# Attention stage: Pool start-up memset ordering and the split probability-times-value matmuls

A Trainium2 kernel in raw Bass, reviewed for correctness before it was run.

## The reference

~~~python
import numpy as np
import jax
import jax.numpy as jnp
def _softmax(x, axis=-1):
    return jax.nn.softmax(x, axis=axis)
def _gelu(x):
    return jax.nn.gelu(x, approximate=True)
def _silu(x):
    return jax.nn.silu(x)
def _sigmoid(x):
    return jax.nn.sigmoid(x)
def _layernorm(x, axis=-1, eps=1e-05):
    m = jnp.mean(x, axis=axis, keepdims=True)
    v = jnp.var(x, axis=axis, keepdims=True)
    return (x - m) / jnp.sqrt(v + eps)
def _scatter_add(tgt, idx, src, axis=0):
    return tgt.at[idx].add(src)
def _segment_sum(src, seg, n):
    return jax.ops.segment_sum(src, seg, n)
kernel_name = 'mk_conv_preact_d2_conv_nchw8_r2_1a1ac5'
def setup_inputs(seed: int=0):
    np.random.seed(seed)
    _w = jnp.asarray
    def _rec_inputs():
        import jax
        import jax.numpy as jnp
        _gk = jax.random.key(seed)
        x = 7.22e-05 + 1 * jax.random.normal(jax.random.fold_in(_gk, 1), (2, 8, 256, 512), jnp.float32)
        return x
    x = _rec_inputs()
    def _L0_conv_setup():
        import jax, jax.numpy as jnp
        import numpy as np
        import math
        B, C, F, W = (2, 8, 256, 512)
        HEADS = 8
        def _mcl(x, Wm, b):
            return jnp.einsum('bcgw,cfg->bcfw', x, Wm) + b[None, :, :, None]
        def _conv(x, w, b, pad):
            y = jax.lax.conv_general_dilated(x, w, window_strides=(1, 1), padding=[(0, 0), (pad, pad)], dimension_numbers=('NCHW', 'OIHW', 'NCHW'))
            return y + b[None, :, None, None]
        def _rope(t):
            d = t.shape[-1]
            seq = t.shape[-2]
            inv_freq = 1.0 / 10000.0 ** (jnp.arange(0, d, 2, dtype=jnp.float32) / d)
            freqs = jnp.arange(seq, dtype=jnp.float32)[:, None] * inv_freq[None, :]
            emb = jnp.repeat(freqs, 2, axis=-1)
            cos, sin = (jnp.cos(emb), jnp.sin(emb))
            tp = t.reshape(t.shape[:-1] + (d // 2, 2))
            rot = jnp.stack([-tp[..., 1], tp[..., 0]], axis=-1).reshape(t.shape)
            return t * cos.astype(t.dtype) + rot * sin.astype(t.dtype)
        key = jax.random.key(seed)
        ks = jax.random.split(key, 18)
        s = 0.02
        d = {'x': jax.random.normal(ks[0], (B, C, F, W), dtype=jnp.float32)}
        names = ['q', 'k', 'v', 'o']
        for i, n in enumerate(names):
            d['W' + n] = jax.random.normal(ks[1 + 4 * i], (C, F, F), dtype=jnp.float32) * s
            d['b' + n] = jnp.zeros((C, F), dtype=jnp.float32)
            kw = 7 if n != 'o' else 1
            d[n + '_conv_w'] = jax.random.normal(ks[2 + 4 * i], (C, C, 1, kw), dtype=jnp.float32) * s
            d[n + '_conv_b'] = jnp.zeros((C,), dtype=jnp.float32)
        return d
    _L0_conv_all = _L0_conv_setup()
    _L0_conv_in = {k: v for k, v in _L0_conv_all.items() if k in ('Wq', 'bq', 'q_conv_w', 'q_conv_b', 'Wk', 'bk', 'k_conv_w', 'k_conv_b', 'Wv', 'bv', 'v_conv_w', 'v_conv_b', 'Wo', 'bo', 'o_conv_w', 'o_conv_b')}
    del _L0_conv_all
    def _L1_conv_setup():
        import jax, jax.numpy as jnp
        import numpy as np
        PI = np.float32(np.pi)
        def compute_maps(height, width, ky, kx, stride=1, dilation=1):
            az = jnp.linspace(-1.0 + 1.0 / width, 1.0 - 1.0 / width, width, dtype=jnp.float32) * PI
            po = jnp.linspace(1.0 / (2 * height), 1.0 - 1.0 / (2 * height), height, dtype=jnp.float32) * PI
            azimuth, polar = jnp.meshgrid(az[::stride], po[::stride], indexing='xy')
            h, w = azimuth.shape
            sin_a, cos_a = (jnp.sin(azimuth), jnp.cos(azimuth))
            sin_p, cos_p = (jnp.sin(polar), jnp.cos(polar))
            axis_z = jnp.stack([sin_p * sin_a, -cos_p, sin_p * cos_a], axis=-1)
            axis_x = jnp.stack([cos_a, jnp.zeros_like(azimuth), -sin_a], axis=-1)
            axis_y = jnp.stack([cos_p * sin_a, sin_p, cos_p * cos_a], axis=-1)
            xv = jnp.arange(kx, dtype=jnp.float32) - kx // 2
            yv = jnp.arange(ky, dtype=jnp.float32) - ky // 2
            xx, yy = jnp.meshgrid(xv, yv, indexing='xy')
            scale = jnp.float32(dilation) * PI / height
            xyz = axis_z[:, :, None, None, :] + axis_x[:, :, None, None, :] * (xx * scale)[None, None, :, :, None] + axis_y[:, :, None, None, :] * (yy * scale)[None, None, :, :, None]
            xyz = xyz.reshape(h, w, ky * kx, 3)
            polar_s = jnp.arctan2(jnp.sqrt(xyz[..., 0] ** 2 + xyz[..., 2] ** 2), -xyz[..., 1])
            azim_s = jnp.arctan2(xyz[..., 0], xyz[..., 2])
            x_coords = (azim_s + PI) / (2 * PI) * width - 0.5
            y_coords = polar_s / PI * height - 0.5
            return (x_coords, y_coords)
        def bilinear_sample(x, gx, gy):
            B, C, H, W = x.shape
            x0f = jnp.floor(gx)
            y0f = jnp.floor(gy)
            wx = gx - x0f
            wy = gy - y0f
            x0 = x0f.astype(jnp.int32)
            y0 = y0f.astype(jnp.int32)
            x1 = x0 + 1
            y1 = y0 + 1
            x0 = jnp.mod(x0, W)
            x1 = jnp.mod(x1, W)
            y0 = jnp.clip(y0, 0, H - 1)
            y1 = jnp.clip(y1, 0, H - 1)
            xf = x.reshape(B, C, H * W)
            def gather(yi, xi):
                idx = (yi * W + xi).reshape(-1)
                return xf[:, :, idx].reshape(B, C, *yi.shape)
            v = gather(y0, x0) * ((1 - wx) * (1 - wy)) + gather(y0, x1) * (wx * (1 - wy)) + gather(y1, x0) * ((1 - wx) * wy) + gather(y1, x1) * (wx * wy)
            return v
        key = jax.random.key(seed)
        k1, k2, k3 = jax.random.split(key, 3)
        B, C, H, W = (2, 8, 256, 512)
        out_c, ky, kx = (8, 3, 3)
        x = jax.random.normal(k1, (B, C, H, W), dtype=jnp.float32)
        weight = jax.random.normal(k2, (out_c, C, ky, kx), dtype=jnp.float32) * 0.1
        bias = jax.random.normal(k3, (out_c,), dtype=jnp.float32) * 0.05
        return {'x': x, 'weight': weight, 'bias': bias}
    _L1_conv_all = _L1_conv_setup()
    _L1_conv_in = {k: v for k, v in _L1_conv_all.items() if k in ('weight', 'bias')}
    del _L1_conv_all
    return {'x': x, 'L0_conv_Wq': _L0_conv_in['Wq'], 'L0_conv_bq': _L0_conv_in['bq'], 'L0_conv_q_conv_w': _L0_conv_in['q_conv_w'], 'L0_conv_q_conv_b': _L0_conv_in['q_conv_b'], 'L0_conv_Wk': _L0_conv_in['Wk'], 'L0_conv_bk': _L0_conv_in['bk'], 'L0_conv_k_conv_w': _L0_conv_in['k_conv_w'], 'L0_conv_k_conv_b': _L0_conv_in['k_conv_b'], 'L0_conv_Wv': _L0_conv_in['Wv'], 'L0_conv_bv': _L0_conv_in['bv'], 'L0_conv_v_conv_w': _L0_conv_in['v_conv_w'], 'L0_conv_v_conv_b': _L0_conv_in['v_conv_b'], 'L0_conv_Wo': _L0_conv_in['Wo'], 'L0_conv_bo': _L0_conv_in['bo'], 'L0_conv_o_conv_w': _L0_conv_in['o_conv_w'], 'L0_conv_o_conv_b': _L0_conv_in['o_conv_b'], 'L1_conv_weight': _L1_conv_in['weight'], 'L1_conv_bias': _L1_conv_in['bias']}
def reference(x, L0_conv_Wq, L0_conv_bq, L0_conv_q_conv_w, L0_conv_q_conv_b, L0_conv_Wk, L0_conv_bk, L0_conv_k_conv_w, L0_conv_k_conv_b, L0_conv_Wv, L0_conv_bv, L0_conv_v_conv_w, L0_conv_v_conv_b, L0_conv_Wo, L0_conv_bo, L0_conv_o_conv_w, L0_conv_o_conv_b, L1_conv_weight, L1_conv_bias):
    import jax
    import jax.numpy as jnp
    def _L0_conv_ref(x, Wq, bq, q_conv_w, q_conv_b, Wk, bk, k_conv_w, k_conv_b, Wv, bv, v_conv_w, v_conv_b, Wo, bo, o_conv_w, o_conv_b):
        import jax, jax.numpy as jnp
        import numpy as np
        import math
        B, C, F, W = (2, 8, 256, 512)
        HEADS = 8
        def _mcl(x, Wm, b):
            return jnp.einsum('bcgw,cfg->bcfw', x, Wm) + b[None, :, :, None]
        def _conv(x, w, b, pad):
            y = jax.lax.conv_general_dilated(x, w, window_strides=(1, 1), padding=[(0, 0), (pad, pad)], dimension_numbers=('NCHW', 'OIHW', 'NCHW'))
            return y + b[None, :, None, None]
        def _rope(t):
            d = t.shape[-1]
            seq = t.shape[-2]
            inv_freq = 1.0 / 10000.0 ** (jnp.arange(0, d, 2, dtype=jnp.float32) / d)
            freqs = jnp.arange(seq, dtype=jnp.float32)[:, None] * inv_freq[None, :]
            emb = jnp.repeat(freqs, 2, axis=-1)
            cos, sin = (jnp.cos(emb), jnp.sin(emb))
            tp = t.reshape(t.shape[:-1] + (d // 2, 2))
            rot = jnp.stack([-tp[..., 1], tp[..., 0]], axis=-1).reshape(t.shape)
            return t * cos.astype(t.dtype) + rot * sin.astype(t.dtype)
        b, c, h, w = x.shape
        dh = h // HEADS
        def split_heads(y):
            return y.transpose(0, 1, 3, 2).reshape(b, c, w, HEADS, dh).transpose(0, 1, 3, 2, 4)
        q = _rope(split_heads(_conv(_mcl(x, Wq, bq), q_conv_w, q_conv_b, 3)))
        k = _rope(split_heads(_conv(_mcl(x, Wk, bk), k_conv_w, k_conv_b, 3)))
        v = split_heads(_conv(_mcl(x, Wv, bv), v_conv_w, v_conv_b, 3))
        qk = jnp.einsum('bceqd,bcekd->bceqk', q.astype(jnp.float32), k.astype(jnp.float32)) / math.sqrt(h)
        a = jax.nn.softmax(qk, axis=-1)
        o = jnp.einsum('bceqk,bcekd->bceqd', a, v.astype(jnp.float32))
        o = o.transpose(0, 1, 3, 2, 4).reshape(b, c, w, h).transpose(0, 1, 3, 2)
        return _conv(_mcl(o, Wo, bo), o_conv_w, o_conv_b, 0)
    def _L1_conv_ref(x, weight, bias):
        import jax, jax.numpy as jnp
        import numpy as np
        PI = np.float32(np.pi)
        def compute_maps(height, width, ky, kx, stride=1, dilation=1):
            az = jnp.linspace(-1.0 + 1.0 / width, 1.0 - 1.0 / width, width, dtype=jnp.float32) * PI
            po = jnp.linspace(1.0 / (2 * height), 1.0 - 1.0 / (2 * height), height, dtype=jnp.float32) * PI
            azimuth, polar = jnp.meshgrid(az[::stride], po[::stride], indexing='xy')
            h, w = azimuth.shape
            sin_a, cos_a = (jnp.sin(azimuth), jnp.cos(azimuth))
            sin_p, cos_p = (jnp.sin(polar), jnp.cos(polar))
            axis_z = jnp.stack([sin_p * sin_a, -cos_p, sin_p * cos_a], axis=-1)
            axis_x = jnp.stack([cos_a, jnp.zeros_like(azimuth), -sin_a], axis=-1)
            axis_y = jnp.stack([cos_p * sin_a, sin_p, cos_p * cos_a], axis=-1)
            xv = jnp.arange(kx, dtype=jnp.float32) - kx // 2
            yv = jnp.arange(ky, dtype=jnp.float32) - ky // 2
            xx, yy = jnp.meshgrid(xv, yv, indexing='xy')
            scale = jnp.float32(dilation) * PI / height
            xyz = axis_z[:, :, None, None, :] + axis_x[:, :, None, None, :] * (xx * scale)[None, None, :, :, None] + axis_y[:, :, None, None, :] * (yy * scale)[None, None, :, :, None]
            xyz = xyz.reshape(h, w, ky * kx, 3)
            polar_s = jnp.arctan2(jnp.sqrt(xyz[..., 0] ** 2 + xyz[..., 2] ** 2), -xyz[..., 1])
            azim_s = jnp.arctan2(xyz[..., 0], xyz[..., 2])
            x_coords = (azim_s + PI) / (2 * PI) * width - 0.5
            y_coords = polar_s / PI * height - 0.5
            return (x_coords, y_coords)
        def bilinear_sample(x, gx, gy):
            B, C, H, W = x.shape
            x0f = jnp.floor(gx)
            y0f = jnp.floor(gy)
            wx = gx - x0f
            wy = gy - y0f
            x0 = x0f.astype(jnp.int32)
            y0 = y0f.astype(jnp.int32)
            x1 = x0 + 1
            y1 = y0 + 1
            x0 = jnp.mod(x0, W)
            x1 = jnp.mod(x1, W)
            y0 = jnp.clip(y0, 0, H - 1)
            y1 = jnp.clip(y1, 0, H - 1)
            xf = x.reshape(B, C, H * W)
            def gather(yi, xi):
                idx = (yi * W + xi).reshape(-1)
                return xf[:, :, idx].reshape(B, C, *yi.shape)
            v = gather(y0, x0) * ((1 - wx) * (1 - wy)) + gather(y0, x1) * (wx * (1 - wy)) + gather(y1, x0) * ((1 - wx) * wy) + gather(y1, x1) * (wx * wy)
            return v
        out_c, in_c, ky, kx = weight.shape
        H, W = (x.shape[-2], x.shape[-1])
        gx, gy = compute_maps(H, W, ky, kx, stride=1, dilation=1)
        v = bilinear_sample(x, gx, gy)
        w = weight.reshape(out_c, in_c, ky * kx)
        y = jnp.einsum('bchwk,ock->bohw', v, w) + bias[None, :, None, None]
        return y
    def _gn(v, G=4, eps=1e-05):
        B_, C_, H_, W_ = v.shape
        g = v.reshape(B_, G, C_ // G, H_, W_)
        m = jnp.mean(g, axis=(2, 3, 4), keepdims=True)
        s = jnp.var(g, axis=(2, 3, 4), keepdims=True)
        return ((g - m) / jnp.sqrt(s + eps)).reshape(v.shape)
    def _ln_c(v, eps=1e-06):
        m = jnp.mean(v, axis=1, keepdims=True)
        s = jnp.var(v, axis=1, keepdims=True)
        return (v - m) / jnp.sqrt(s + eps)
    def _ln_t(v, eps=1e-05):
        m = jnp.mean(v, axis=-1, keepdims=True)
        s = jnp.var(v, axis=-1, keepdims=True)
        return (v - m) / jnp.sqrt(s + eps)
    def _to_tokens(v):
        B_, C_, H_, W_ = v.shape
        return v.reshape(B_, C_, H_ * W_).transpose(0, 2, 1)
    def _from_tokens(t, like):
        B_, C_, H_, W_ = like.shape
        return t.transpose(0, 2, 1).reshape(B_, C_, H_, W_)
    x = x + _L0_conv_ref(_gn(x), L0_conv_Wq, L0_conv_bq, L0_conv_q_conv_w, L0_conv_q_conv_b, L0_conv_Wk, L0_conv_bk, L0_conv_k_conv_w, L0_conv_k_conv_b, L0_conv_Wv, L0_conv_bv, L0_conv_v_conv_w, L0_conv_v_conv_b, L0_conv_Wo, L0_conv_bo, L0_conv_o_conv_w, L0_conv_o_conv_b)
    x = x + _L1_conv_ref(_gn(x), L1_conv_weight, L1_conv_bias)
    return x
_drawn_inputs = setup_inputs
def setup_inputs(seed=0):
    import zlib
    import numpy as np
    out = dict(_drawn_inputs(seed))
    spreads = {'L0_conv_bq': (0.0, 0.8),
     'L0_conv_q_conv_b': (0.0, 0.8),
     'L0_conv_bk': (0.0, 0.8),
     'L0_conv_k_conv_b': (0.0, 0.8),
     'L0_conv_bv': (0.0, 0.8),
     'L0_conv_v_conv_b': (0.0, 0.8),
     'L0_conv_bo': (0.0, 0.8),
     'L0_conv_o_conv_b': (0.0, 0.1)}
    factors = {'L0_conv_Wq': 8.0,
     'L0_conv_q_conv_w': 8.0,
     'L0_conv_Wk': 8.0,
     'L0_conv_k_conv_w': 8.0,
     'L0_conv_Wv': 8.0,
     'L0_conv_v_conv_w': 8.0,
     'L0_conv_Wo': 8.0,
     'L0_conv_o_conv_w': 8.0,
     'L1_conv_bias': 3.633}
    for name, (base, spread) in spreads.items():
        noise = np.random.default_rng([zlib.crc32(name.encode()), seed]).standard_normal(out[name].shape)
        drawn = base * np.exp(spread * noise) if base else spread * noise
        out[name] = jnp.asarray(drawn.astype(out[name].dtype))
    for name, factor in factors.items():
        out[name] = (out[name] * factor).astype(out[name].dtype)
    return out
~~~

## The kernel before

This version failed with a data race:

~~~text
RaceCondition: Serialization hazard (Pool instruction with Q7 core 6 writing SBUF partitions 96-111 then Pool instruction with Q7 core 0 writing SBUF partitions 96-111): the earlier instruction is Pool instruction #52 and engine Pool is only synchronized with Pool instructions through #51 when the current instruction issues; two Q7 cores both reading, or both writing, the same 16 SBUF partitions at the same time can corrupt data and hang the Pool engine (seen on trn2 hardware). Make the Pool engine wait for the earlier instruction's completion before it issues the current one.
Earlier instruction:
I-10501 :  PL Memset out=[dt.float32@wmix_set:[[128, 128], [1, 128]]] mode=Const constant=0  update:S[a_wzero]++1
Current instruction:
I-10502 :  PL Memset out=[dt.bfloat16@a_k0_set+393216:[[4096, 2], [1, 4096]]] mode=Const constant=16256  update:S[a_keys_set]++1
~~~

Parts that the change does not touch are left out, as marked.

~~~python
import math
from contextlib import ExitStack
import numpy as np
import concourse.bass as bass
from concourse import mybir
FP32 = mybir.dt.float32
BF16 = mybir.dt.bfloat16
ALU = mybir.AluOpType
ACT = mybir.ActivationFunctionType
AX = mybir.AxisListType
B, C, F, W = 2, 8, 256, 512
P = 128
HEADS = 8
DH = F // HEADS
GROUPS = 4
CPG = C // GROUPS
FH = F // P
QKV = 3 * F
TAPS = 7
PAD = TAPS // 2
KW = P // C
OW = KW - TAPS + 1
WINDOWS = -(-W // OW)
WPAD = WINDOWS * OW
YROWS = WPAD + 2 * PAD
KR = P // C
OR = KR - 3
BLOCKS = -(-F // OR)
# ... lines 29 to 85 left out
SPHERE_WINDOWS, SPHERE_POLAR, SPHERE_SIDE, SPHERE_CENTRE = sphere_plan()
ENTRIES = SPHERE_SIDE.shape[1] // OR
CHUNK = 32
CHUNKS = -(-ENTRIES // CHUNK)
SPHERE_SIDE, SPHERE_CENTRE = (np.pad(a, ((0, 0), (0, (CHUNKS * CHUNK - ENTRIES) * OR))) for a in (SPHERE_SIDE, SPHERE_CENTRE))
# ... lines 91 to 99 left out
SPHERE_RUNS = sphere_runs()
NEAR = max(abs(s) for blk in SPHERE_WINDOWS for s in blk[3])
POLAR_SLOTS = [(s, r) for blk in SPHERE_POLAR for t in blk[2] for s, r in t]
PAD_L = -min(s for s, _ in POLAR_SLOTS)
PAD_R = max(s for s, _ in POLAR_SLOTS) + 1
TOP = max(r for _, r in POLAR_SLOTS if r < F // 2) + 1
BOTTOM = F - min(r for _, r in POLAR_SLOTS if r >= F // 2)
def rope_tables():
    inv = (np.float32(1.0) / np.float32(10000.0) ** (np.arange(0, DH, 2, dtype=np.float32) / np.float32(DH))).astype(np.float32)
    angle = (np.arange(WPAD, dtype=np.float32)[:, None] * inv[None, :]).astype(np.float32)
    cos = np.repeat(np.cos(angle.astype(np.float64)), 2, -1).T
    sin = np.repeat(np.sin(angle.astype(np.float64)), 2, -1).T
    sin = sin * np.where(np.arange(DH) % 2 == 0, -1.0, 1.0)[:, None]
    scale = 1.0 / math.sqrt(F)
    out = []
    for t in (cos, sin):
        t = np.tile(np.stack([t * scale, t], 1), (P // DH, 1, 1)).reshape(P, 2, 1, 2, WPAD // 2)
# ... lines 117 to 131 left out
def allocators(nc, ctx):
    def sb(name, shape, dt=FP32):
        return ctx.enter_context(nc.sbuf_tensor(name, shape, dt))
    def ps(name, shape):
        return ctx.enter_context(nc.psum_tensor(name, shape, FP32))
    def sem(name):
        return ctx.enter_context(nc.semaphore(name))
# ... lines 139 to 144 left out
def project(nc, T, Y, band, qk_bias, v_bias):
    with ExitStack() as ctx:
        sb, ps, sem = allocators(nc, ctx)
        GT = CPG * FH
# ... lines 149 to 167 left out
        WT = W // P
# ... lines 169 to 191 left out
        EARLY = 2
        ORDER = [(b, g) for g in range(GROUPS) for b in range(B)]
# ... lines 194 to 268 left out
        @block.gpsimd
        def _(pool):
            nc.gpsimd.memset(ones[:], 1.0 / P).then_inc(ones_set, 1)
            nc.gpsimd.memset(zero[:], 0.0).then_inc(zero_set, 1)
            for i in range(C // 2):
                for cc in range(2):
                    pool.wait_ge(wh_done, 2 * i + cc + 1)
                    nc.gpsimd.tensor_tensor(wl[cc][:], w[cc][:], wh[cc][:], ALU.subtract).then_inc(w_split, 1)
                for k in range(EARLY + 2 * i, min(EARLY + 2 * i + 2, len(ORDER))):
                    b, g = ORDER[k]
                    t0 = (b * C + g * CPG) * FH
                    if k == EARLY:
                        pool.wait_ge(x_lo, EARLY)
                    pool.wait_ge(x_hi, k + 1)
                    nc.gpsimd.tensor_tensor(xl[:, t0:t0 + GT, :], x[:, t0:t0 + GT, :], xh[:, t0:t0 + GT, :], ALU.subtract).then_inc(x_lo, 1)
        @block.vector
# ... lines 285 to 329 left out
        def _(pe):
# ... lines 331 to 333 left out
            nc.tensor.matmul(acc[WT - 1][:, 0, 0:B * GROUPS], ones[:], mv[:, :, 0], start=True, stop=True)
            nc.tensor.matmul(acc[WT - 1][:, 0, B * GROUPS:2 * B * GROUPS], ones[:], mv[:, :, 1], start=True, stop=False).then_inc(stat_sums, 1)
            pe.wait_ge(group_stats, B * GROUPS + 2)
            nc.tensor.matmul(acc[WT - 1][:, 0, B * GROUPS:2 * B * GROUPS], ones[:], dev2[:], start=False, stop=True).then_inc(stat_sums, 1)
            with pe.Fori(0, C // 2) as i:
                for cc in range(2):
                    pe.wait_ge(w_split, 2 * i + cc + 1)
                    for b in range(B):
                        pe.wait_ge(x_lo, i * 2 + b + 1)
                        for t in range(WT):
                            n = (i * 2 + cc) * B + b
                            pe.wait_ge(y_ready[t], 1 + n)
                            for half in range(2):
                                cols = slice(half * (QKV // 2), (half + 1) * (QKV // 2))
                                for fh in range(FH):
# ... lines 349 to 351 left out
                                    out = acc[t][:, half, 0:QKV // 2]
                                    nc.tensor.matmul(out, hi, wh[cc][:, fh, cols], start=fh == 0, stop=False)
                                    nc.tensor.matmul(out, hi, wl[cc][:, fh, cols], start=False, stop=False)
                                    last = nc.tensor.matmul(out, lo, wh[cc][:, fh, cols], start=False, stop=fh == FH - 1)
                            last.then_inc(acc_full[cc], 1)
def convolve(nc, T, Y, QK, V, band, qk_bias, v_bias):
    with ExitStack() as ctx:
        sb, ps, sem = allocators(nc, ctx)
        KF = 2 * FH
        SLOTS = 4
        LOADED = 8
        START = LOADED
        RW = WINDOWS // 4
        BR = WINDOWS // RW
        ROUNDS = B * BR
        CW = 2 * RW * OW
        OI = C // 4
        LEAD = 2
# ... lines 370 to 456 left out
        def _(v):
# ... lines 458 to 484 left out
            def low(r, x):
                v.wait_ge(hi_done, item(r, x) + 1)
                v.wait_ge(lo_stored[x], START + 16 * OI * (r - LEAD))
                nc.vector.tensor_tensor(flat(lo[x]), values(r, x), flat(hi[x]), ALU.subtract).then_inc(lo_done, 1)
            def full_round(r, first=False, convolving=True):
                turn(r, 0)
                if not first:
# ... lines 492 to 517 left out
            for r in range(ROUNDS, ROUNDS + LEAD):
                full_round(r, convolving=False)
            add(ROUNDS + LEAD - 1, 1)
            low(ROUNDS + LEAD - 1, 1)
        @block.gpsimd
        def _(pool):
            pool.wait_ge(tables_in, 32)
            def products(r, tables):
                for x in range(2):
                    pool.wait_ge(turn_done, item(r, x) + 1)
                    if not isinstance(r, int) or x == 0:
                        nc.gpsimd.tensor_tensor(values(r, x), values(r, x), tables[0], ALU.mult).then_inc(cos_done, 1)
                    nc.gpsimd.tensor_tensor(flat(turned[x]), flat(turned[x]), tables[1], ALU.mult).then_inc(sin_done, 1)
            for first in range(LEAD, ROUNDS + LEAD, 2):
                half = (first - LEAD) // 2 % 2
                tables = [t[:, half:half + 1].broadcast_to([P, OI, KF * CW]) for t in (cos, sin)]
                if first < ROUNDS:
                    with pool.Fori(first, first + 2) as r:
                        products(r, tables)
                else:
# ... lines 538 to 540 left out
        def _(act):
            LAST = ROUNDS + LEAD - 1
# ... lines 543 to 569 left out
            def store_low(r, x):
                act.wait_ge(lo_done, START + item(r, x) + 1)
                store(r, x, 1, lo, lo_stored)
            def full_round(r, done, first=False, convolving=True):
                if convolving:
                    windows(r, range(0, 4))
# ... lines 576 to 597 left out
            for r in range(ROUNDS, ROUNDS + LEAD):
                full_round(r, ROUNDS * RW, convolving=False)
            high(LAST, 1)
            store_high(LAST, 1)
# ... lines 602 to 605 left out
def attend(nc, T, QK, V, Z, mixing):
    with ExitStack() as ctx:
        sb, ps, sem = allocators(nc, ctx)
        wmix, bmix, group, slot, side, centre, w_side, w_centre = mixing
        QT = W // P
        STEPS = HEADS * QT
        CHANNELS = 2
        UNITS = B * CHANNELS
        ITERATIONS = C // CHANNELS
        DV = DH + 1
        KROWS = 3 * DH
        SHIFTED = KROWS + 2
        PROBS = 4
        SPLITS = 3
# ... lines 620 to 624 left out
        v = [sb(f"a_v{s}", [P, QT, F]) for s in range(2)]
        vp = [sb(f"a_vp{s}", [P, QT * HEADS, DV + DH], BF16) for s in range(2)]
        wo = [sb(f"a_wo{s}", [P, FH, F]) for s in range(CHANNELS)]
        bo = [sb(f"a_bo{s}", [P, FH]) for s in range(CHANNELS)]
        negmax = [sb(f"a_negmax{u}", [P, STEPS]) for u in range(UNITS)]
        maxparts = [sb(f"a_maxparts{u}", [P, 2 * HEADS, QT], BF16) for u in range(UNITS)]
        maxrows = [sb(f"a_maxrows{u}", [2 * HEADS, W], BF16) for u in range(UNITS)]
        vf = [sb(f"a_vf{s}", [P, HEADS, DV]) for s in range(2)]
        prob = [sb(f"a_prob{s}", [P, QT, W]) for s in range(PROBS)]
        ph = [prob[s][:].bitcast(BF16).rearrange("p k (w t) -> p k w t", t=2)[:, :, :, 1] for s in range(PROBS)]
        pl = [sb(f"a_pl{s}", [P, SPLITS, W], BF16) for s in range(PROBS)]
        inverse = [sb(f"a_inverse{s}", [P, QT]) for s in range(2)]
        oT = sb("a_oT", [P, FH, W])
        z = [sb(f"a_z{s}", [P, W]) for s in range(FH)]
        row = [ps(f"a_row{s}", [P, W]) for s in range(2)]
        col = [ps(f"a_col{s}", [P, W]) for s in range(2)]
        mix = [ps(f"a_mix{s}", [P, QT, DV]) for s in range(2)]
        turned = ps("a_turned", [2 * HEADS, W])
        out = ps("a_out", [P, W])
        const_in = sem("a_const_in")
        wzero = sem("a_wzero")
        mixing_in = sem("a_mixing_in")
        ident16_set = sem("a_ident16_set")
        ones_set = sem("a_ones_set")
        keys_set = sem("a_keys_set")
        qk_in = [sem(f"a_qk_in{u}") for u in range(UNITS)]
        max_in = [sem(f"a_max_in{u}") for u in range(UNITS)]
# ... lines 652 to 670 left out
        z_stored = [sem(f"a_z_stored{s}") for s in range(FH)]
        QK_LOADS = 6
        SPLIT = STEPS
        EXP = STEPS + 7
        MIX = EXP + 2 * QT
        NORM = MIX + QT
        TAIL = NORM + (HEADS - 1) * QT + 3
        BODY = UNITS * STEPS
        assert TAIL + 2 * 2 * FH + 2 < BODY
        def pipeline(engine, ops):
            at = [[f for p, f in ops if p == t] for t in range(2 * BODY)]
            for t in range(BODY):
                for f in at[t]:
                    f(0)
            with engine.Fori(0, ITERATIONS - 1) as i:
                for t in range(BODY):
                    for f in at[BODY + t]:
                        f(i)
                    for f in at[t]:
                        f(i + 1)
            for t in range(BODY, 2 * BODY):
                for f in at[t]:
                    f(ITERATIONS - 1)
        def steps(first, emit, kinds=range(QT)):
            return [(STEPS * u + first + t, lambda i, u=u, t=t: emit(i, u, t // QT, t % QT))
                    for u in range(UNITS) for t in range(STEPS) if t % QT in kinds]
        def heads(first, emit):
            return [(STEPS * u + first + QT * h, lambda i, u=u, h=h: emit(i, u, h)) for u in range(UNITS) for h in range(HEADS)]
        def units(first, emit):
            return [(STEPS * u + first, lambda i, u=u: emit(i, u)) for u in range(UNITS)]
        def tails(first, emit, kinds=range(2 * FH)):
            return [(STEPS * u + first + 2 * j, lambda i, u=u, j=j: emit(i, u, j)) for u in range(UNITS) for j in kinds]
        block = ctx.enter_context(nc.Block())
        @block.sync
        def _(sp):
            sp.dma_start(ident[:], T["ident"]).then_inc(const_in, 16)
            def load(i):
                for u in range(UNITS):
                    s, c, unit = u % B, CHANNELS * i + u // B, UNITS * i + u
                    if used(unit - UNITS + 1):
                        sp.wait_ge(col_full, STEPS * (unit - UNITS + 1))
                    src = QK[s, bass.ds(c, 1), :, :, :, 0:W].rearrange("a p k (h d) w -> p k (a d) h w", d=DH)
                    for r, (qpart, kpart) in enumerate(((0, 0), (0, 1), (1, 0))):
                        sp.dma_start(q[u][r * DH:(r + 1) * DH], src[qpart, 0]).then_inc(qk_in[u], 16)
                        sp.dma_start(k[u][r * DH:(r + 1) * DH], src[kpart, 1]).then_inc(qk_in[u], 16)
                    if used(unit - 1):
                        sp.wait_ge(v_lo, unit - 1)
                    sp.dma_start(v[u % 2][:], V[s, bass.ds(c, 1), 0:W].rearrange("a (t p) f -> p (a t) f", p=P)).then_inc(v_in[u % 2], 16)
                    if s == B - 1:
                        if used(unit - UNITS + 1):
                            sp.wait_ge(out_kept, 2 * FH * (unit - UNITS + 1))
                        sp.dma_start(wo[u // B][:], T["w_o"][bass.ds(c, 1)].rearrange("a (h p) f -> p (a h) f", p=P)).then_inc(wo_in[u // B], 16)
                        sp.dma_start(bo[u // B][:], T["b_o"][bass.ds(c, 1)].rearrange("a p h -> p (a h)")).then_inc(wo_in[u // B], 16)
            load(0)
            sp.wait_ge(wzero, 1)
            for r in range(KR):
                sp.dma_start(wmix[r * C:(r + 1) * C, r * C:(r + 1) * C], T["w_mix"]).then_inc(mixing_in, 16)
            sp.dma_start(bmix[:], T["b_mix"].rearrange("(a c) n -> a c n", a=1).broadcast_to([KR, C, 1])).then_inc(mixing_in, 16)
            sp.dma_start(group[:], T["same_group"]).then_inc(mixing_in, 16)
            sp.dma_start(slot[:], T["slot"]).then_inc(mixing_in, 16)
            for kx in range(3):
                for ky in range(3):
                    to = w_centre if kx == 1 else w_side
                    p0 = (ky if kx == 1 else kx // 2 * 3 + ky) * KR
                    sp.dma_start(to[p0:p0 + KR], T["w_sphere"][kx, ky:ky + 1].broadcast_to([KR, C, C])).then_inc(mixing_in, 16)
            sp.dma_start(side[:], T["side"]).then_inc(mixing_in, 16)
            sp.dma_start(centre[:], T["centre"]).then_inc(mixing_in, 16)
            with sp.Fori(1, ITERATIONS) as i:
                load(i)
            sp.wait_ge(mixing_in, 16 * (KR + 2 + 3 + 9))
        @block.tensor
        def _(pe):
            pe.wait_ge(const_in, 16)
            pe.wait_ge(ident16_set, 1)
            def row_scores(i, u, h, qt):
                step = BODY * i + STEPS * u + QT * h + qt
                if h == 0 and qt == 0:
                    pe.wait_ge(qk_in[u], 16 * QK_LOADS * (i + 1))
                if used(step - 1):
                    pe.wait_ge(max_done, step - 1)
                nc.tensor.matmul(row[qt % 2][:], q[u][0:KROWS, h, qt * P:(qt + 1) * P], k[u][0:KROWS, h, :],
                                 start=True, stop=True).then_inc(row_full, 1)
            def turn_max(i, u):
                unit = UNITS * i + u
                pe.wait_ge(max_split, unit + 1)
                if used(unit):
                    pe.wait_ge(max_kept, unit)
                for qt in range(QT):
                    last = nc.tensor.matmul(turned[:, qt * P:(qt + 1) * P], maxparts[u][:, :, qt], ident16[:], start=True, stop=True)
                last.then_inc(max_turned, 1)
            def col_scores(i, u, h, kt):
                step = BODY * i + STEPS * u + QT * h + kt
                if h == 0 and kt == 0:
                    pe.wait_ge(keys_set, UNITS)
                    pe.wait_ge(max_in[u], 16 * (i + 1))
                if used(step - 1):
                    pe.wait_ge(exp_done, step - 1)
                nc.tensor.matmul(col[kt % 2][:], k[u][:, h, kt * P:(kt + 1) * P], q[u][:, h, :],
                                 start=True, stop=True).then_inc(col_full, 1)
            def mix_step(i, u, h, qt):
                head = HEADS * (UNITS * i + u) + h
                if qt == 0:
                    if h == 0:
                        pe.wait_ge(v_lo, UNITS * i + u + 1)
                        pe.wait_ge(v_full, UNITS * i + u + 1)
                    pe.wait_ge(lo_pool, SPLITS * (head + 1))
                    pe.wait_ge(exp_done, QT * (head + 1))
                    if used(head - 1):
                        pe.wait_ge(normed, head - 1)
                at = slice(qt * P, (qt + 1) * P)
                for kt in range(SPLITS):
                    vpart = vp[u % 2][:, kt * HEADS + h, :]
                    nc.tensor.matmul(mix[h % 2][:, qt, :], ph[h % PROBS][:, kt, at], vpart[:, 0:DV], start=kt == 0, stop=False)
                    nc.tensor.matmul(mix[h % 2][:, qt, 0:DH], ph[h % PROBS][:, kt, at], vpart[:, DV:], start=False, stop=False)
                    nc.tensor.matmul(mix[h % 2][:, qt, :], pl[h % PROBS][:, kt, at], vpart[:, 0:DV], start=False, stop=False)
                nc.tensor.matmul(mix[h % 2][:, qt, :], prob[h % PROBS][:, SPLITS, at], vf[u % 2][:, h, :],
                                 start=False, stop=True).then_inc(mixed, 1)
            def tail(i, u, j):
                unit = UNITS * i + u
                if j == 0:
                    pe.wait_ge(normed, HEADS * (unit + 1))
                if used(2 * FH * unit + j):
                    pe.wait_ge(out_kept, 2 * FH * unit + j)
                if j < FH:
                    for qt in range(QT):
                        last = nc.tensor.transpose(out[:, qt * P:(qt + 1) * P], o[u % 2][:, qt, j * P:(j + 1) * P], ident[:])
                else:
                    fo = j - FH
                    if fo == 0:
                        pe.wait_ge(wo_in[u // B], 32 * (i + 1))
                    for fh in range(FH):
                        last = nc.tensor.matmul(out[:], wo[u // B][:, fh, fo * P:(fo + 1) * P], oT[:, fh, :],
                                                start=fh == 0, stop=fh == FH - 1)
                last.then_inc(out_full, 1)
            pipeline(pe, units(SPLIT + 1, turn_max) + steps(EXP, col_scores) + steps(0, row_scores) + steps(MIX, mix_step)
                     + tails(TAIL, tail))
        @block.vector
        def _(ve):
            ve.wait_ge(const_in, 16)
            nc.vector.tensor_copy(ident16[:], ident[:]).then_inc(ident16_set, 1)
            for s in range(2):
                nc.vector.memset(vp[s][:, :, DH:DV], 1.0).then_inc(ones_set, 1)
                nc.vector.memset(vf[s][:, :, DH:DV], 1.0).then_inc(ones_set, 1)
            def row_max(i, u, h, qt):
                step = BODY * i + STEPS * u + QT * h + qt
                ve.wait_ge(row_full, step + 1)
                nc.vector.reduce_max(negmax[u][:, QT * h + qt:QT * h + qt + 1], row[qt % 2][:], AX.X, negate=True).then_inc(max_done, 1)
            def split_max(i, u):
                unit = UNITS * i + u
                high, low = (maxparts[u][:, n * HEADS:(n + 1) * HEADS, :].rearrange("p h t -> p (h t)") for n in range(2))
                ve.wait_ge(max_done, STEPS * (unit + 1))
                nc.vector.tensor_copy(high, negmax[u][:]).then_inc(max_hi, 1)
                ve.wait_ge(max_hi, unit + 1)
                nc.vector.tensor_tensor(low, negmax[u][:], high, ALU.subtract).then_inc(max_split, 1)
            def invert(i, u, h):
                ve.wait_ge(mixed, QT * (HEADS * (UNITS * i + u) + h + 1))
                nc.vector.reciprocal(inverse[h % 2][:].unsqueeze(2), mix[h % 2][:, :, DH:DV]).then_inc(inverted, 1)
            def norm(i, u, h):
                unit, head = UNITS * i + u, HEADS * (UNITS * i + u) + h
                if h == 0 and used(unit - 1):
                    ve.wait_ge(out_full, 2 * FH * (unit - 2) + FH)
                ve.wait_ge(inverted, head + 1)
                nc.vector.tensor_tensor(o[u % 2][:, :, h * DH:(h + 1) * DH], mix[h % 2][:, :, 0:DH],
                                        inverse[h % 2][:].unsqueeze(2).broadcast_to([P, QT, DH]), ALU.mult).then_inc(normed, 1)
            pipeline(ve, steps(0, row_max) + units(SPLIT, split_max) + heads(NORM, invert) + heads(NORM + 1, norm))
        @block.scalar
        def _(act):
            act.wait_ge(ones_set, 4)
            def v_high(i, u):
                unit = UNITS * i + u
                act.wait_ge(v_in[u % 2], 16 * (UNITS // 2 * i + u // 2 + 1))
                if used(unit - 1):
                    act.wait_ge(mixed, STEPS * (unit - 1))
                nc.scalar.activation(vp[u % 2][:, :, 0:DH], v[u % 2][:].rearrange("p t (h d) -> p (t h) d", d=DH), ACT.Copy).then_inc(v_hi, 1)
                nc.scalar.activation(vf[u % 2][:, :, 0:DH], v[u % 2][:, SPLITS, :].rearrange("p (h d) -> p h d", d=DH), ACT.Copy).then_inc(v_full, 1)
            def keep_max(i, u):
                unit = UNITS * i + u
                act.wait_ge(max_turned, unit + 1)
                nc.scalar.activation(maxrows[u][:], turned[:], ACT.Copy).then_inc(max_kept, 1)
            def load_max(i, u):
                act.wait_ge(max_kept, UNITS * i + u + 1)
                act.dma_start(q[u][KROWS:SHIFTED], maxrows[u][:]).then_inc(max_in[u], 16)
            def exp(i, u, h, kt):
                head = HEADS * (UNITS * i + u) + h
                if kt == 0 and used(head - PROBS + 1):
                    act.wait_ge(mixed, QT * (head - PROBS + 1))
                act.wait_ge(col_full, QT * head + kt + 1)
                nc.scalar.activation(prob[h % PROBS][:, kt, :], col[kt % 2][:], ACT.Exp).then_inc(exp_done, 1)
            def keep_out(i, u, j):
                unit = UNITS * i + u
                act.wait_ge(out_full, 2 * FH * unit + j + 1)
                if j < FH:
                    nc.scalar.activation(oT[:, j, :], out[:], ACT.Copy).then_inc(out_kept, 1)
                else:
                    if used(unit):
                        act.wait_ge(z_stored[j - FH], 16 * unit)
                    nc.scalar.activation(z[j - FH][:], out[:], ACT.Identity, bias=bo[u // B][:, j - FH:j - FH + 1]).then_inc(out_kept, 1)
            def store_z(i, u, j):
                unit, fo = UNITS * i + u, j - FH
                act.wait_ge(out_kept, 2 * FH * unit + j + 1)
                act.dma_start(Z[u % B, fo * P:(fo + 1) * P, bass.ds(CHANNELS * i + u // B, 1)].rearrange("f a w -> f (a w)"),
                              z[fo][:]).then_inc(z_stored[fo], 16)
            pipeline(act, units(SPLIT + 2, keep_max) + units(SPLIT + 3, load_max) + units(EXP - 2, v_high) + steps(EXP, exp)
                     + tails(TAIL + 1, keep_out) + tails(TAIL + 2, store_z, kinds=range(FH, 2 * FH)))
            for fo in range(FH):
                act.wait_ge(z_stored[fo], 16 * B * C)
        @block.gpsimd
        def _(pool):
            nc.gpsimd.memset(wmix[:], 0.0).then_inc(wzero, 1)
            for u in range(UNITS):
                nc.gpsimd.memset(k[u][KROWS:SHIFTED], 1.0).then_inc(keys_set, 1)
            def v_low(i, u):
                pool.wait_ge(v_hi, UNITS * i + u + 1)
                nc.gpsimd.tensor_tensor(vp[u % 2][:, :, DV:], v[u % 2][:].rearrange("p t (h d) -> p (t h) d", d=DH),
                                        vp[u % 2][:, :, 0:DH], ALU.subtract).then_inc(v_lo, 1)
            def low_part(i, u, h, kt):
                head = HEADS * (UNITS * i + u) + h
                pool.wait_ge(exp_done, QT * head + kt + 1)
                nc.gpsimd.tensor_tensor(pl[h % PROBS][:, kt, :], prob[h % PROBS][:, kt, :], ph[h % PROBS][:, kt, :],
                                        ALU.subtract).then_inc(lo_pool, 1)
            pipeline(pool, units(EXP - 1, v_low) + steps(EXP + 1, low_part, kinds=range(SPLITS)))
def residual(nc, T, Z, X1, S, mixing, mat_h, mat_l):
    with ExitStack() as ctx:
        sb, ps, sem = allocators(nc, ctx)
        wmix, bmix, group, slot, side, centre, w_side, w_centre = mixing
        NB = F // KR
        U = 4
        TURNS = NB // 2 // U
        START = 2 * U
        z = [sb(f"r_z{s}", [P, 2, W]) for s in range(U)]
        x = [sb(f"r_x{s}", [P, 2, W]) for s in range(U)]
        x1 = [sb(f"r_x1{s}", [P, 2, NEAR + W + NEAR]) for s in range(U)]
        stats = sb("r_stats", [P, B, NB, 6])
        mv = sb("r_mv", [P, B, 2])
        small = sb("r_small", [P, 8, B])
        out = sb("r_out", [P, B, 2])
        l_side = sb("r_l_side", [P, C, P])
        l_centre = sb("r_l_centre", [P, C, P])
        acc = [ps(f"r_acc{s}", [P, W]) for s in range(4)]
        made = [ps(f"r_made{s}", [P, CHUNK * OR]) for s in range(2)]
        sums = ps("r_sums", [P, 2, B])
        KS = 2 * 3 * KR
        KC = 3 * KR
        z_in = [sem(f"r_z_in{s}") for s in range(U)]
        x_in = [sem(f"r_x_in{s}") for s in range(U)]
        acc_full = sem("r_acc_full")
        x1_ready = sem("r_x1_ready")
        wrapped = sem("r_wrapped")
        stats_done = sem("r_stats_done")
        x1_stored = [sem(f"r_x1_stored{s}") for s in range(U)]
        l_ready = sem("r_l_ready")
        made_full = sem("r_made_full")
        mat_hi = sem("r_mat_hi")
        mat_lo = sem("r_mat_lo")
        aggregated = sem("r_aggregated")
        summed = sem("r_summed")
        dve = sem("r_dve")
        std_ready = sem("r_std_ready")
        s_stored = sem("r_s_stored")
        block = ctx.enter_context(nc.Block())
        def pairs(engine):
            for b in range(B):
                with engine.Fori(0, TURNS) as i:
                    for s in range(U):
                        yield b, i, s, (b * TURNS + i) * U + s
        def matrices(b, i, s, n, emit):
            for e in range(2):
                emit(e, 2 * s + e, b * TURNS + i, 2 * n + e)
        def of_channel(mat, o, chunk):
            return mat[:, bass.ds(chunk * CHUNK, CHUNK), o::C].rearrange("p e h -> p (e h)")
        assert CHUNKS == B * TURNS and 2 * U == C
        @block.sync
        def _(sp):
            for b, i, s, n in pairs(sp):
                rows = bass.ds((i * U + s) * 2 * KR, 2 * KR)
                sp.wait_ge(acc_full, START + 2 * (n - U) + 2)
                sp.dma_start(z[s][:], Z[b, rows].rearrange("(t h) c w -> (h c) t w", t=2)).then_inc(z_in[s], 16)
                sp.wait_ge(x1_ready, START + 2 * (n - U) + 2)
                for t in range(2):
                    sp.dma_start(x[s][:, t, :], T["x"][b, :, bass.ds(((i * U + s) * 2 + t) * KR, KR)].rearrange("c h w -> h c w")).then_inc(x_in[s], 16)
        @block.tensor
        def _(pe):
            primed(pe, [acc_full], START)
            pe.wait_ge(l_ready, 2 * C)
            def make(e, o, chunk, k):
                pe.wait_ge(mat_lo, START + k - 1)
                cols = bass.ds(chunk * (CHUNK * OR), CHUNK * OR)
                nc.tensor.matmul(made[e][:], l_side[0:KS, o, :], side[0:KS, cols],
                                 start=True, stop=False)
                nc.tensor.matmul(made[e][:], l_centre[0:KC, o, :], centre[0:KC, cols],
                                 start=False, stop=True).then_inc(made_full, 1)
            for b, i, s, n in pairs(pe):
                pe.wait_ge(z_in[s], 16 * (b * TURNS + i + 1))
                pe.wait_ge(x1_ready, START + 2 * (n - 2) + 2)
                for t in range(2):
                    nc.tensor.matmul(acc[s % 2 * 2 + t][:], wmix[:], z[s][:, t, :], start=True, stop=True).then_inc(acc_full, 1)
                matrices(b, i, s, n, make)
            pe.wait_ge(aggregated, B)
            nc.tensor.matmul(sums[:, 0, :], group[:], mv[:, :, 0], start=True, stop=True)
            nc.tensor.matmul(sums[:, 1, :], group[:], mv[:, :, 1], start=True, stop=False).then_inc(summed, 1)
            pe.wait_ge(dve, 3)
            nc.tensor.matmul(sums[:, 1, :], group[:], small[:, 2, :], start=False, stop=True).then_inc(summed, 1)
        @block.vector
        def _(v):
            primed(v, [x1_ready, mat_lo], START)
            for o in range(C):
                for k, w_, l_ in ((KS, w_side, l_side), (KC, w_centre, l_centre)):
                    nc.vector.tensor_tensor(l_[0:k, o, :].rearrange("p (s c) -> p s c", c=C),
                                            w_[0:k, o, :].unsqueeze(1).broadcast_to([k, KR, C]),
                                            slot[0:k].unsqueeze(2).broadcast_to([k, KR, C]), ALU.mult).then_inc(l_ready, 1)
            def low(e, o, chunk, k):
                v.wait_ge(mat_hi, k + 1)
                nc.vector.tensor_tensor(of_channel(mat_l, o, chunk), made[e][:],
                                        of_channel(mat_h, o, chunk), ALU.subtract).then_inc(mat_lo, 1)
            for b, i, s, n in pairs(v):
                v.wait_ge(x_in[s], 32 * (b * TURNS + i + 1))
                v.wait_ge(x1_stored[s], START + 16 * (b * TURNS + i))
                for t in range(2):
                    v.wait_ge(acc_full, START + 2 * n + t + 1)
                    nc.vector.scalar_tensor_tensor(x1[s][:, t, NEAR:NEAR + W], acc[s % 2 * 2 + t][:], bmix[:], x[s][:, t, :],
                                                   ALU.add, ALU.add).then_inc(x1_ready, 1)
                for t in range(2):
                    v.wait_ge(x1_ready, START + 2 * n + t + 1)
                    nc.vector.bn_stats(stats[:, b, bass.ds((i * U + s) * 2 + t, 1), :].rearrange("p a n -> p (a n)"),
                                       x1[s][:, t, NEAR:NEAR + W]).then_inc(stats_done, 1)
                matrices(b, i, s, n, low)
            v.wait_ge(stats_done, B * NB)
# ... lines 998 to 1031 left out
def sphere(nc, T, X1, XP, S, mat_h, mat_l, out):
    with ExitStack() as ctx:
        sb, ps, sem = allocators(nc, ctx)
        M = OR * C
        WSPAN = W + max(max(blk[3]) - min(blk[3]) for blk in SPHERE_WINDOWS)
# ... lines 1037 to 1057 left out
        NCONST = 2
# ... lines 1059 to 1085 left out
        NW = len(SPHERE_WINDOWS)
# ... lines 1087 to 1114 left out
        @block.gpsimd
        def _(pool):
            pieces = ((0, NEAR + W - PAD_L, PAD_L), (PAD_L, NEAR, W), (PAD_L + W, NEAR, PAD_R))
            for to_row, row, rows in ((0, 0, TOP), (TOP, F - BOTTOM, BOTTOM)):
                for to, frm, cols in pieces:
                    pool.dma_start(XP[:, to_row:to_row + rows, :, to:to + cols].rearrange("b h c w -> b (h c) w"),
                                 X1[:, row:row + rows, :, frm:frm + cols].rearrange("b h c w -> b (h c) w")).then_inc(widened, 16)
            pool.wait_ge(widened, 16 * 6)
            for t, m, k, s, r in polar_loads():
                r = r if r < TOP else r - (F - BOTTOM) + TOP
                pool.dma_start(polar[m * C:(m + k) * C, t], XP[:, r:r + k, :, PAD_L + s:PAD_L + s + W + 1].rearrange("b h c w -> (h c) b w")
                             ).then_inc(polar_in, 16)
        @block.scalar
# ... lines 1128 to 1188 left out
        def _(pe):
            def products(b, e, columns, start, stop):
                hi = mat_h[:, bass.ds(e, 1), :].rearrange("p a m -> p (a m)")
                lo = mat_l[:, bass.ds(e, 1), :].rearrange("p a m -> p (a m)")
                nc.tensor.matmul(acc[b][0:M, :], hi, xh[b][:, columns:columns + W], start=start, stop=False)
                nc.tensor.matmul(acc[b][0:M, :], hi, xl[b][:, columns:columns + W], start=False, stop=False)
                return nc.tensor.matmul(acc[b][0:M, :], lo, xh[b][:, columns:columns + W], start=False, stop=stop)
            for at, h0, n, r0, shifts, e0 in windows(pe):
                for b in range(B):
# ... lines 1198 to 1211 left out
def program(nc, T, out):
    def dram(name, shape, dt=FP32):
        return nc.dram_tensor(name, shape, dt).ap()
    Y = dram("Y", (B, YROWS, C, QKV))
    QK = dram("QK", (B, C, 2, 2, F, WPAD), BF16)
    V = dram("V", (B, C, WPAD, F))
    Z = dram("Z", (B, F, C, W))
    X1 = dram("X1", (B, F, C, NEAR + W + NEAR))
    XP = dram("XP", (B, TOP + BOTTOM, C, PAD_L + W + PAD_R))
    S = dram("S", (P, B, 2))
# ... lines 1222 to 1243 left out
def kernel(**inputs):
# ... lines 1245 to 1263 left out
    }
    nc = bacc.Bacc("TRN2", target_bir_lowering=False, num_devices=1)
    T, ins = {}, {}
    for name, v in arrays.items():
        v = np.ascontiguousarray(v)
        ins["in_" + name] = v
        T[name] = nc.dram_tensor("in_" + name, v.shape, mybir.dt.from_np(v.dtype), kind="ExternalInput").ap()
    out = nc.dram_tensor("out", a["x"].shape, mybir.dt.from_np(a["x"].dtype), kind="ExternalOutput").ap()
# ... lines 1272 to 1274 left out
~~~

## The change

The change makes the Pool engine wait for each of its start-up memsets in `attend` before issuing the next one. Q7 cores that reach the same partitions from instructions with different start partitions then no longer overlap. It also adds the low-times-low product to the bf16-split probability × value accumulation. The three split key tiles then carry all four partial products, while the fourth tile stays in fp32.

~~~diff
--- before.py
+++ after.py
@@ -782,8 +782,9 @@
                     vpart = vp[u % 2][:, kt * HEADS + h, :]
                     nc.tensor.matmul(mix[h % 2][:, qt, :], ph[h % PROBS][:, kt, at], vpart[:, 0:DV], start=kt == 0, stop=False)
                     nc.tensor.matmul(mix[h % 2][:, qt, 0:DH], ph[h % PROBS][:, kt, at], vpart[:, DV:], start=False, stop=False)
                     nc.tensor.matmul(mix[h % 2][:, qt, :], pl[h % PROBS][:, kt, at], vpart[:, 0:DV], start=False, stop=False)
+                    nc.tensor.matmul(mix[h % 2][:, qt, 0:DH], pl[h % PROBS][:, kt, at], vpart[:, DV:], start=False, stop=False)
                 nc.tensor.matmul(mix[h % 2][:, qt, :], prob[h % PROBS][:, SPLITS, at], vf[u % 2][:, h, :],
                                  start=False, stop=True).then_inc(mixed, 1)
             def tail(i, u, j):
                 unit = UNITS * i + u
@@ -876,10 +877,14 @@
                 act.wait_ge(z_stored[fo], 16 * B * C)
         @block.gpsimd
         def _(pool):
             nc.gpsimd.memset(wmix[:], 0.0).then_inc(wzero, 1)
+            pool.wait_ge(wzero, 1)
             for u in range(UNITS):
+                if u:
+                    pool.wait_ge(keys_set, u)
                 nc.gpsimd.memset(k[u][KROWS:SHIFTED], 1.0).then_inc(keys_set, 1)
+            pool.wait_ge(keys_set, UNITS)
             def v_low(i, u):
                 pool.wait_ge(v_hi, UNITS * i + u + 1)
                 nc.gpsimd.tensor_tensor(vp[u % 2][:, :, DV:], v[u % 2][:].rearrange("p t (h d) -> p (t h) d", d=DH),
                                         vp[u % 2][:, :, 0:DH], ALU.subtract).then_inc(v_lo, 1)
~~~

## The check

The check is the build for the chip, then a run in the instruction-level simulator with its race detector on. The run must end, and the outputs must be finite and agree with the reference within bounds. The ways it can end:

A. it passes
B. a data race: two accesses to the same memory (SBUF, PSUM or DRAM) that nothing orders, a PSUM bank conflict among them
C. a semaphore race: a wait that different increments can meet, or an increment or clear that is not ordered with a wait and can change what the wait sees
D. deadlock or hang: instructions wait on each other for ever, whether the build finds the cycle, the simulator stops, or the run times out
E. NaN or inf turns up in an output or on the way
F. wrong values: finite, but they differ from the reference by more than the check allows
G. a read of memory that was never written or still holds another tile's data, or an access out of bounds
H. the build refuses the kernel: no space, an operand or instruction that the hardware rules do not allow, or a check of the builder such as low-precision accumulation
I. the chip stops the program with an error

## The review, before the run

**Pool start-up.** The reported pair was the 128-partition `wmix` memset and the two-partition memset at 96.
- `pool.wait_ge(wzero, 1)` now separates them. `wzero` has one increment, and sp waits on the same value.
- The key memsets are chained with `pool.wait_ge(keys_set, u)`. Pool alone increments `keys_set`, so each value has a single producer.
- `pool.wait_ge(keys_set, UNITS)` closes the hazard against the first 128-partition `v_low`. Later Pool operations all start at partition 0, so core and partition stay matched.
- No cycle arises, because nothing before these waits depends on another engine.
- The key DMAs write rows 0–95 and the memsets write 96–97. `col_scores` waits `keys_set, UNITS`.

**Added matmul.** The lhsT is `pl` [128,128] bf16 and the rhs is `vpart[:, DV:]` [128,32], the shape already used with `ph`.
- It sits between the `start=kt == 0` matmul and the `stop=True` matmul, in columns already written. Successive `qt` groups share a bank but never interleave.
- PE reads `pl` and `vp` before the matmul that increments `mixed`. The reuse guards (`mixed, QT * (head - PROBS + 1)` and `mixed, STEPS * (unit - 1)`) therefore still cover it.

**PSUM.** row 2 + col 2 + mix 2 + turned 1 + out 1 = 8 banks. Each reuse is guarded by `max_done`, `exp_done`, `normed`, `max_kept` or `out_kept`.

**Other buffers.**
- q/k reload waits for `col_full` of unit−4, and row scores come earlier on PE.
- `maxrows` is covered through `max_in`, then PE, then `max_turned`.
- `o`, `oT`, `z`, `wo` and `bo` are each released by `out_full`, `out_kept` or `z_stored` at the right count.
- `inverse` is covered by `inverted` and `normed`.
- `mixing_in` totals 16 + 3 + 9 + 2 = 30 DMAs, which matches `KR + 2 + 3 + 9`.

**Numerics.** The shift by −max is the same for numerator and denominator, so its bf16 split error cancels. The new product only adds accuracy.

**Least trusted: reloading `v`.** Each `v[u % 2]` has three readers per unit n:
- ACT's first activation, counted by `v_hi`.
- ACT's second activation, which reads `v[u % 2][:, SPLITS, :]` into `vf` and is counted by `v_full`.
- Pool's `v_low`, counted by `v_lo`.

sp refills the buffer for unit n+2 after only `sp.wait_ge(v_lo, unit - 1)`. That proves `v_low(n)` finished, and through `v_hi` that the first activation finished. It says nothing of the second activation, which follows the `v_hi` increment on ACT.

With numbers: `load(0)`, u=2 waits `v_lo >= 1`, then writes all of `v[0]`. Pool's `v_low(0)` waited only `v_hi >= 1`. The `vf` copy for unit 0 is the next ACT instruction and no wait on this path covers it.

Other paths to sp do not help:
- For u=2 at i=0, neither `col_full` nor `out_kept` has yet been waited for.
- In steady state, `col_full` reaches unit n−2 for the load of n+2, and `out_kept` covers units older than n.
- Pool's earlier `low_part` waits do not help. Before `v_low(n)` (slot 32n+38) they see `exp` only up to ACT slot 32n+36. For u=0 in the loop they reach slot 32n+37, but that `exp` is emitted ahead of `v_high(n)`, which sits in slot 32n+37.
- PE does wait on `v_full`, but sp does not inherit that wait in time.

In time the DMA probably lands after the short ACT copy. The earlier report, however, judged by what an engine is synchronized through, not by elapsed time. On that basis this is an unordered ACT read against a DMA write of `v[0]`, partitions 0–127, slice 3. The Pool stop came at the start of this block, before this point could be reached.

The remedy would be `sp.wait_ge(v_full, unit - 1)` beside the `v_lo` wait.

Chances: A 0.30, B 0.58, C 0.02, D 0.02, E 0.01, F 0.04, G 0.01, H 0.01, I 0.01.
Forecast: B.

## The result

The version failed with a data race.

~~~text
RaceCondition: Single-core race (core 0)
WRITE(a_v0) without proper synchronization with prior op READ(a_v0) which is Activation instruction #242, but this WRITE is only synchronized with Activation instructions through #241. The current op is SDMA packets on HWDGE queue of SP (qSPDynamicHW) engines 0,1,2,3,4,5,6,7,8,9,10,11,12,13,14,15 (#330 on engine 0).
Prior Instruction I-9952 : ACT Activation out=[dt.float32@a_vf0_set:[[264, 128], [33, 8], [1, 32]]] in=[dt.float32@a_v0_set+768:[[1024, 128], [1, 256]], 0, 1, 0] func=ActivationFunctionType.Copy  update:S[a_v_full]++1
Current Instruction I-3067 :  SP DMACopy wait:S[a_v_lo]>=1 out=[dt.float32@a_v0_set:[[1024, 128], [256, 4], [1, 256]]] in=[dt.float32@V_set+133120:[[256, 128], [32768, 4], [1, 256]]] queue=qSPDynamicHW mode=Copy oob_is_err=True cce_op=AluOpType.bypass single_packet=False ant_dge_precooked=True  update:S[a_v_in0]+=16
~~~

## The repair

A later version passed the same check. Against the failing version:

~~~diff
--- before.py
+++ after.py
@@ -709,18 +709,19 @@
                     s, c, unit = u % B, CHANNELS * i + u // B, UNITS * i + u
                     if used(unit - UNITS + 1):
                         sp.wait_ge(col_full, STEPS * (unit - UNITS + 1))
                     src = QK[s, bass.ds(c, 1), :, :, :, 0:W].rearrange("a p k (h d) w -> p k (a d) h w", d=DH)
                     for r, (qpart, kpart) in enumerate(((0, 0), (0, 1), (1, 0))):
                         sp.dma_start(q[u][r * DH:(r + 1) * DH], src[qpart, 0]).then_inc(qk_in[u], 16)
                         sp.dma_start(k[u][r * DH:(r + 1) * DH], src[kpart, 1]).then_inc(qk_in[u], 16)
                     if used(unit - 1):
                         sp.wait_ge(v_lo, unit - 1)
+                        sp.wait_ge(v_full, unit - 1)
                     sp.dma_start(v[u % 2][:], V[s, bass.ds(c, 1), 0:W].rearrange("a (t p) f -> p (a t) f", p=P)).then_inc(v_in[u % 2], 16)
                     if s == B - 1:
                         if used(unit - UNITS + 1):
                             sp.wait_ge(out_kept, 2 * FH * (unit - UNITS + 1))
                         sp.dma_start(wo[u // B][:], T["w_o"][bass.ds(c, 1)].rearrange("a (h p) f -> p (a h) f", p=P)).then_inc(wo_in[u // B], 16)
                         sp.dma_start(bo[u // B][:], T["b_o"][bass.ds(c, 1)].rearrange("a p h -> p (a h)")).then_inc(wo_in[u // B], 16)
             load(0)
             sp.wait_ge(wzero, 1)
             for r in range(KR):
~~~

## Why

**The fault.** Every `v[u % 2]` buffer is read three times per unit, by two engines:
- ACT's first activation in `v_high` copies all of `v` to `vp` and increments `v_hi`.
- ACT's second activation copies `v[u % 2][:, SPLITS, :]` to `vf` and increments `v_full`.
- Pool's `v_low` waits `pool.wait_ge(v_hi, UNITS * i + u + 1)`, reads `v`, and increments `v_lo`.

SP refills the buffer for a later unit after only this:

`sp.wait_ge(v_lo, unit - 1)`

The chain from that wait runs from `v_lo` through Pool's `v_low` and `v_hi` to ACT's first activation, and ends there. The second activation is issued after the one that increments `v_hi`, so no link in the chain covers it.

**Matching the message.**
- The source offset is `V_set+133120`. `OW` is 16 − 7 + 1 = 10, `WINDOWS` is 52 and `WPAD` is 520, so one channel of `V` is 520 × 256 = 133120 elements. The DMA therefore loads s = 0, c = 1, which is u = 2 of `load(0)`, unit 2. Its wait is `unit - 1` = 1, printed as `wait:S[a_v_lo]>=1`.
- The prior read starts at `a_v0_set+768`, which is 3 × 256, the slice `SPLITS`. It writes `a_vf0` and increments `a_v_full`, so it is the second activation.
- That read belongs to unit 0. Unit 2's copy needs `v_in[0]` at 32, which only this DMA supplies.
- The tool numbers the read #242 and finds the DMA synchronized through #241. The code issues the `vp` copy immediately before the `vf` copy with no wait between them. By that order #241 is the activation that incremented `v_hi`.

**Origin.** The SP wait and the `vf` copy both stand in the version before the change. That version stopped on the Pool memsets in the same stage. The new waits on `wzero` and `keys_set` removed that report, and the run then reached this one. Those waits and the added `pl` × `vpart[:, DV:]` matmul play no part in the race.

**The repair.** It adds one line, `sp.wait_ge(v_full, unit - 1)`, and the later version passes.
- `v_full` rises by one per unit, and ACT handles units in order. A value of `unit - 1` therefore means that the `vf` copy of unit − 2, the previous user of this buffer, has completed.
- This is a real ordering of the DMA behind the read, so it cures the race and does not merely silence the check.
- The `v_lo` wait is still needed, because `v_full` does not show that Pool's read has ended.
- It adds no cycle. The `v_full` increments it waits for depend on loads that SP issued earlier.

**Not settled.** The message names only the first refill. The same wait serves every later refill and, by the code, has the same gap, but no run shows one of them reported. No run shows wrong values from the overlap either. The pass shows the final numerics are within bounds, but does not isolate what the added matmul contributes.

## On a chip

Nothing orders the DMA behind the `vf` copy on a chip either, and an overlap would silently put unit 2's values into unit 0's fp32 fourth tile. It is improbable in time: by the timings on the Trainium skill's ScalarE and GPSIMD pages, the 256-element copy takes about 0.4 µs straight after the `vp` copy, while the 1024-element Pool subtraction that must finish before the DMA takes about 2 µs. This rests on those pages and the code; no chip run is shown.

## The review in hindsight

The review was right, in both the letter and the place. The deciding step was to list all readers of `v[u % 2]` and ask which of them the refill's wait proves finished: "It says nothing of the second activation, which follows the `v_hi` increment on ACT." It then worked out unit 2 of `load(0)` with `v_lo >= 1`, which is the DMA the tool reports, and named the wait the repair adds.

It also closed the alternative routes by which SP might have learned of the copy: `col_full`, `out_kept`, the `low_part` waits and PE's `v_full` wait. It did not let the likely timing settle the question. It noted that the DMA probably lands later, but judged by what is synchronized, as the earlier report did.

No real flaw shows. Its steady-state argument for later units is consistent with the code, but the run stopped at the first refill and does not test it.

## What to carry to other kernels

Before a buffer is refilled, list every reader and check that what the refill waits on implies each reader's completion. A semaphore chained through another engine covers at most the instruction that increments it and what is ordered before that one; a second reader issued just after it on the same engine is not covered. When a change clears one race report, re-check the unchanged buffer reuse downstream, because the earlier stop may have hidden older gaps.
